# A change to a kernel

A Trainium2 kernel in raw Bass for eight cores. Each change is traced through the code before it is run; then its result is given, and at the end why.

## The inputs

From the reference program:

~~~python
kernel_name = 'mk_macaron_d2_jaxref_r8_9ea596'
~~~

The reference program's inputs, by name, type and shape, before any split over the cores:

~~~text
L0_attn_x: float32 [32, 256, 128]
L0_attn_w_qkv: float32 [384, 128]
L0_attn_w_proj: float32 [128, 128]
L0_attn_b_proj: float32 [128]
L0_ffn_W_r: float32 [128, 128]
L0_ffn_W_k: float32 [128, 128]
L0_ffn_W_v: float32 [128, 128]
L0_ffn_mu_r: float32 [128]
L0_ffn_mu_k: float32 [128]
L1_attn_W_qkv: float32 [128, 3072]
L1_attn_b_qkv: float32 [3072]
L1_attn_W_out: float32 [1024, 128]
L1_attn_b_out: float32 [128]
L1_ffn_weight: float32 [128, 128]
L1_ffn_alpha: float32 [1]
L1_ffn_bias: float32 [128]
~~~

## The kernel

This version passes the check below. Parts that the changes do not touch are left out, as marked.

~~~python
from contextlib import ExitStack
import numpy as np
import concourse.bass as bass
import concourse.mybir as mybir
from concourse.bass_utils import run_bass_kernel_spmd
F32 = mybir.dt.float32
F32R = mybir.dt.float32r
ALU = mybir.AluOpType
ACT = mybir.ActivationFunctionType
AX_X = mybir.AxisListType.X
CORES = 8
BATCH, S, C = 32, 256, 128
NB = BATCH // CORES
P = 128
J = S // P
H, D = 16, 64
# ... lines 17 to 32 left out
DVE_PIECES = (0, 1, 3, 4, 5)
NORM, UPDATE = "dve", "dve"
WARM_GAP, WARM_SHARE = 0.374, 0.02
# ... lines 36 to 43 stand in the diff
        eng.wait_ge(sem, value)
class Pair:
    def __init__(self, n):
        self.n = n
        self.b, self.pr = divmod(n, PAIRS)
        self.slot = n % 2
        self.at = n % SLOTS
# ... lines 51 to 55 left out
def macaron_kernel(nc, x_in, w_qkv0, w_proj0, b_proj0, W_r, W_k, W_v, mu_r, mu_k,
                   W_qkv1, b_qkv1, W_out1, b_out1, w_tern, alpha, bias_tern, pos_t, x_out):
    ctx = ExitStack()
    with ctx:
        def sb(name, shape, dt=F32):
            return ctx.enter_context(nc.sbuf_tensor(name, shape, dt))
        def sem(name):
            return ctx.enter_context(nc.semaphore(name))
        def sems(prefix, names):
            return {n: sem(f"{prefix}_{n}") for n in names.split()}
        x = sb("x", [P, NB, J, C])
        ident, ones = sb("ident", [P, P]), sb("ones", [P, P])
# ... lines 68 to 72 left out
        FR, FK, FV, WQ, WK, WV, WP, TW = range(8)
# ... lines 74 to 92 left out
        nmax0, den0, rden0 = (sb(n, [P, NB, J]) for n in ("nmax0", "den0", "rden0"))
        wqk_hi, wqk_lo = sb("wqk_hi", [P, 2, HD], F32R), sb("wqk_lo", [P, 2, HD], F32R)
        wvo_hi, wvo_lo = sb("wvo_hi", [P, H, C], F32R), sb("wvo_lo", [P, H, C], F32R)
        wout = sb("wout", [P, PAIRS, C])
        bqkv = sb("bqkv", [P, 3, PAIRS])
# ... lines 98 to 112 stand in the diff
        w1_raw = sb("w1_raw", [P, 3 * HD])
        p1 = w1_raw[:, 0:4 * J * S].rearrange("p (s h c q) -> p s h c q", s=2, h=2, c=J)
        banks = [ctx.enter_context(nc.psum_tensor(f"bank{i}", [P, 512], F32)) for i in range(8)]
        def halves(b, w=C):
            return banks[b][:, 0:J * w].rearrange("p (j c) -> p j c", j=J)
        def two(ap):
            return ap.rearrange("p (j c) -> p j c", j=J)
        def in_order(ap):
            return ap.rearrange("c (p j) -> c j p", j=J)
        u = sems("setup", "consts_ready ident_zeroed x_loaded0 x_loaded ffn_w_loaded attn0_w_loaded tern_w_loaded "
# ... lines 123 to 129 stand in the diff
        N_CONSTS = 4
        MU_BANK, FR_BANK, FKV_BANK, ATTN0_BANK, TERN_BANK, BQKV_BANK = 2, 6, 3, 3, 3, 3
        def setup_sync(sp):
            sp.dma_start(x_flat[:, 0, :], xin_v[:, 0, :]).then_inc(u["x_loaded0"], 16)
            for k, w in ((FR, W_r), (FV, W_v)):
                sp.dma_start(w_raw[:, k, :], w).then_inc(u["ffn_w_loaded"], 16)
            sp.dma_start(x_flat[:, 1:NB, :], xin_v[:, 1:NB, :]).then_inc(u["x_loaded"], 16)
            sp.dma_start(w_raw[:, WQ:WV + 1, :], w_qkv0.rearrange("(k p) c -> p k c", p=P)
                         ).then_inc(u["attn0_w_loaded"], 16)
            sp.dma_start(w_raw[:, WP, :], w_proj0).then_inc(u["attn0_w_loaded"], 16)
            sp.dma_start(w_raw[:, TW, :], w_tern).then_inc(u["tern_w_loaded"], 16)
            sp.dma_start(alpha_b[:, :], alpha.rearrange("(o c) -> o c", o=1).to_broadcast([P, 1])
                         ).then_inc(u["tern_w_loaded"], 16)
            for row, b in ((bproj_b, b_proj0), (btern_b, bias_tern), (bout_b, b_out1)):
                sp.dma_start(row[:, :], b.rearrange("(o c) -> o c", o=1).to_broadcast([P, C])
                             ).then_inc(u["bias_loaded"], 16)
            sp.dma_start(bqkv_rows[:, :], b_qkv1.rearrange("(r c) -> r c", c=P)).then_inc(u["attn1_b_loaded"], 16)
            for half in range(2):
# ... lines 148 to 158 stand in the diff
            act.dma_start(w_raw[:, FK, :], W_k).then_inc(u["ffn_w_loaded"], 16)
        def setup_pool(pool):
            pool.memset(ident[:, :], 0.0).then_inc(u["ident_zeroed"], 1)
            pool.wait_ge(u["ident_zeroed"], 1)
            pool.affine_select(out=ident[:, :], in_=ident[:, :], compare_op=ALU.not_equal, fill=1.0, base=0,
                               pattern=[[-1, P]], channel_multiplier=1).then_inc(u["consts_ready"], 1)
            pool.memset(ones[:, :], 1.0).then_inc(u["consts_ready"], 1)
            pool.memset(minus_half[:, :], -0.5).then_inc(u["consts_ready"], 1)
            pool.memset(xT[:, :, 0:1], 0.0).then_inc(u["consts_ready"], 1)
        def zeros_pool(par):
            def run(pool):
                pool.memset(k_ones[:, par].bitcast(F32), 0.0).then_inc(u["attn1_zeroed"], 1)
            return run
        def setup_pe(pe):
            for _ in range(WARM_UP):
                pe.transpose(banks[MU_BANK][:, 0:P], ident[:, :], ident[:, :])
            pe.wait_ge(u["ffn_w_loaded"], 16 * 5)
            pe.transpose(banks[MU_BANK][:, 0:2], mu_rows[:, :], ident[0:2, 0:2]).then_inc(u["mu_ready"], 1)
            pe.transpose(banks[FR_BANK][:, 0:P], w_raw[:, FR, :], ident[:, :]).then_inc(u["ffn_wT_ready"], 1)
            for i, k in enumerate((FK, FV)):
                mm = pe.transpose(banks[FKV_BANK][:, i * P:(i + 1) * P], w_raw[:, k, :], ident[:, :])
# ... lines 180 to 190 stand in the diff
            dve.tensor_scalar(mu[:, 2:4], banks[MU_BANK][:, 0:2], -1.0, 1.0, ALU.mult, ALU.add).then_inc(u["mu_ready"], 1)
            dve.wait_ge(u["mu_ready"], 3)
            dve.wait_ge(u["ffn_wT_ready"], 1)
            for out, share in ((wT[:, FR, :], mu[:, 0:1]), (wr_prev[:, :], mu[:, 2:3])):
                dve.tensor_scalar(out, banks[FR_BANK][:, 0:P], share, None, ALU.mult).then_inc(u["ffn_w_ready"], 1)
        def setup_act(act):
            act.wait_ge(u["mu_ready"], 3)
            act.wait_ge(u["ffn_wT_ready"], 2)
            for out, share in ((wT[:, FK, :], mu[:, 1:2]), (wk_prev[:, :], mu[:, 3:4])):
                act.activation(out, banks[FKV_BANK][:, 0:P], ACT.Copy, scale=share).then_inc(u["ffn_w_ready"], 1)
            act.activation(wT[:, FV, :], banks[FKV_BANK][:, P:2 * P], ACT.Copy, scale=0.25).then_inc(u["ffn_w_ready"], 1)
        N_FFN_W = 5
        def attn0_w_pe(pe):
# ... lines 204 to 206 left out
            for i, k in enumerate((WV, WP)):
                mm = pe.transpose(banks[ATTN0_BANK][:, (i + 1) * P:(i + 2) * P], w_raw[:, k, :], ident[:, :])
            mm.then_inc(u["attn0_wT_ready"], 1)
# ... lines 210 to 214 left out
        def attn0_w_act(act):
            at = banks[ATTN0_BANK]
            act.wait_ge(u["attn0_wT_ready"], 1)
            act.activation(w_A[:, :], at[:, 0:P], ACT.Copy, scale=ATTN0_SCALE).then_inc(u["attn0_w_ready"], 1)
            act.copy(wT[:, WV:WP + 1, :].rearrange("p k c -> p (k c)"), at[:, P:3 * P]).then_inc(u["attn0_w_ready"], 1)
# ... lines 220 to 239 left out
        def tern_turn_pe(pe):
            pe.wait_ge(u["tern_chain"], 7)
            pe.transpose(banks[TERN_BANK][:, 0:P], tern_w[:, :], ident[:, :]).then_inc(u["tern_wT_ready"], 1)
        def tern_turned_act(act):
            act.wait_ge(u["tern_wT_ready"], 1)
            act.activation(wT[:, TW, :], banks[TERN_BANK][:, 0:P], ACT.Copy, scale=0.5).then_inc(u["tern_w_ready"], 1)
# ... lines 246 to 253 left out
        def w1_hi_act(i):
            def run(act):
                cols, (hi, _) = w1_piece(i)
                act.wait_ge(u["attn1_w_loaded"], 16)
                act.copy(hi, w1_raw[:, cols]).then_inc(u["w1_hi"], 1)
            return run
        def w1_lo(i):
            def run(eng):
                cols, (hi, lo) = w1_piece(i)
                eng.wait_ge(u["w1_hi"], i + 1)
                eng.tensor_tensor(lo, w1_raw[:, cols], hi.bitcast(F32), ALU.subtract).then_inc(u["w1_lo"], 1)
            return run
        VO_BANK, HALF_PAIRS = 3, PAIRS // 2
# ... lines 267 to 269 left out
        def vo_turn_pe(half):
            def run(pe):
# ... lines 272 to 276 left out
                for i in range(HALF_PAIRS):
                    at = 2 * HD + (half * HALF_PAIRS + i) * P
                    mm = pe.transpose(banks[VO_BANK][:, i * P:(i + 1) * P], w1_raw[:, at:at + P], ident[:, :])
                mm.then_inc(u["vo_turned"], 1)
# ... lines 281 to 287 left out
        def vo_pe(i):
            def run(pe):
# ... lines 290 to 295 left out
                for k in range(HALF_PAIRS):
                    mm = pe.matmul(banks[VO_BANK][:, k * P:(k + 1) * P], wvT[r, half * HALF_PAIRS + k, :],
                                   wout[r, half * HALF_PAIRS + k, :], start=True, stop=True)
                mm.then_inc(u["vo_ready"], 1)
# ... lines 300 to 313 left out
        def v_ones_pool(pool):
            pool.memset(v1[:, :, :, C:VW], 1.0).then_inc(u["v_ones"], 1)
        def bqkv_pe(pe):
            pe.wait_ge(u["tern_w_ready"], 1)
            pe.wait_ge(u["attn1_b_loaded"], 16 * 4)
            pe.transpose(banks[BQKV_BANK][:, 0:3 * PAIRS], bqkv_rows[:, :],
                         ident[0:3 * PAIRS, 0:3 * PAIRS]).then_inc(u["bqkv_T_ready"], 1)
# ... lines 321 to 324 left out
        def bv_rows_pe(pe):
            pe.wait_ge(u["bqk_ready"], 1)
            for i in range(PAIRS):
                mm = pe.matmul(banks[BQKV_BANK][:, P:2 * P], bqkv[:, 2, i:i + 1].to_broadcast([P, P]), wout[:, i, :],
                               start=(i == 0), stop=(i == PAIRS - 1))
            mm.then_inc(u["bv_rows_ready"], 1)
        def bout_dve(dve):
            dve.wait_ge(u["bias_loaded"], 16 * 3)
            dve.wait_ge(u["bv_rows_ready"], 1)
            dve.tensor_tensor(bout_b[:, :], bout_b[:, :], banks[BQKV_BANK][:, P:2 * P],
                              ALU.add).then_inc(u["bout_ready"], 1)
# ... lines 336 to 346 left out
        def ln_deviation(pool, q, s):
            pool.wait_ge(q["moments"], J * (s + 1))
            pool.tensor_scalar(var_eps[:, s, :], moments[:, s, :, 1], EPS, None, ALU.add).then_inc(q["var_ready"], 1)
# ... lines 350 to 359 left out
        def turn_tokens(pe, q, s, out):
            for j in range(J):
                pe.wait_ge(q["xn_ready"], J * s + j + 1)
                mm = pe.transpose(out[:, j, :], xn[:, s, j, :], ident[:, :])
# ... lines 364 to 374 left out
        def ffn_layer(at, q, before):
# ... lines 376 to 382 left out
            def pe(eng, step, s):
# ... lines 384 to 392 left out
                elif step == "gates":
                    if shared(s, at):
                        eng.wait_ge(q["relu_ready"], s + 1)
                    for j in range(J):
                        eng.matmul(two(bank_b(s, at))[:, j, :], xT[:, s, 1 + j::J], wT[:, FR, :], start=True, stop=False)
                        mm = eng.matmul(two(bank_b(s, at))[:, j, :], xT[:, s, j:S:J], wr_prev[:, :], start=False, stop=True)
                    mm.then_inc(q["r_ready"], 1)
                elif step == "values":
                    eng.wait_ge(q["kact_ready"], s + 1)
                    for j in range(J):
                        mm = eng.matmul(two(bank_a(s, at))[:, j, :], kact[:, s, j::J], wT[:, FV, :], start=True, stop=True)
# ... lines 404 to 453 left out
        def attn0_layer(at, q, before):
# ... lines 455 to 459 left out
            def pe(eng, step, s):
                A, B = CHAIN_BANKS[s][at]
# ... lines 462 to 469 left out
                elif step == "values":
                    for c in range(J):
                        mm = eng.matmul(two(bank_a(s, at))[:, c, :], xT[:, s, 1 + c * P:1 + (c + 1) * P], wT[:, WV, :],
                                        start=True, stop=True)
                    mm.then_inc(q["v_ready"], 1)
                elif step == "scores":
# ... lines 476 to 478 left out
                    for j in range(J):
                        mm = eng.matmul(halves(B, S)[:, j, :], xA[:, s, j * P:(j + 1) * P], xT[:, s, 1:1 + S],
                                        start=True, stop=True)
                    mm.then_inc(q["s_ready"], 1)
                elif step == "mix":
# ... lines 484 to 486 left out
                    for j in range(J):
                        eng.wait_ge(q["share_ready"], J * s + j + 1)
                        for c in range(J):
                            mm = eng.matmul(halves(A, S)[:, c, j * P:(j + 1) * P],
                                            prob[:, s, j * S + c * P:j * S + (c + 1) * P],
                                            shares[:, s, j * C:(j + 1) * C], start=True, stop=True)
                    mm.then_inc(q["mix_ready"], 1)
                elif step == "weigh":
                    eng.wait_ge(q["mixed"], s + 1)
                    for c in range(J):
                        mm = eng.matmul(bank_b(s, at), v0[:, s, c * P:(c + 1) * P], mixed[:, s, c * S:(c + 1) * S],
                                        start=(c == 0), stop=(c == J - 1))
                    mm.then_inc(q["y_ready"], 1)
            def act(eng, step, s):
                A, B = CHAIN_BANKS[s][at]
                if step == "turned":
                    eng.wait_ge(q["t_ready"], s + 1)
                    eng.copy(in_order(xT[:, s, 1:1 + S]), two(bank_a(s, at))).then_inc(q["xT_ready"], 1)
                elif step == "queries":
# ... lines 506 to 508 left out
                    eng.copy(xA[:, s, :], bank_b(s, at)).then_inc(q["xA_copied"], 1)
                elif step == "values":
                    eng.wait_ge(q["v_ready"], s + 1)
                    eng.copy(v0[:, s, :], bank_a(s, at)).then_inc(q["v_copied"], 1)
                elif step in ("exp 0", "exp 1"):
                    j = int(step[-1])
                    eng.wait_ge(q["max_ready"], s + 1)
                    eng.activation(prob[:, s, j * S:(j + 1) * S], halves(B, S)[:, j, :], ACT.Exp,
                                   bias=nmax0[:, s, j:j + 1], accum_out=den0[:, s, j:j + 1]).then_inc(q["exp_ready"], 1)
                elif step == "mixed":
                    eng.wait_ge(q["mix_ready"], s + 1)
                    eng.copy(mixed[:, s, :], banks[A][:, :]).then_inc(q["mixed"], 1)
            def dve(eng, step, s):
# ... lines 522 to 539 left out
                elif step == "update":
                    eng.wait_ge(q["y_ready"], s + 1)
                    eng.wait_ge(q["bias_added"], s + 1)
                    eng.tensor_tensor(x_flat[:, s, :], x_flat[:, s, :], bank_b(s, at), ALU.add).then_inc(q["updated"], 1)
# ... lines 544 to 554 left out
        def turn_x(pe, s, out):
            for j in range(J):
                mm = pe.transpose(out[:, j, :], x[:, s, j, :], ident[:, :])
            return mm
        def tern_update(dve, q, s, y):
# ... lines 560 to 562 left out
            for j in range(J):
                dve.scalar_tensor_tensor(out=x[:, s, j, :], in0=y[:, j, :], scalar=rstd[:, s, j:j + 1],
                                         in1=x[:, s, j, :], op0=ALU.mult, op1=ALU.add).then_inc(q["updated"], 1)
        def tern_layer(at, q, before):
# ... lines 567 to 569 left out
            def pe(eng, step, s):
# ... lines 571 to 574 left out
                elif step == "project":
# ... lines 576 to 578 left out
                    for j in range(J):
                        mm = eng.matmul(two(bank_b(s, at))[:, j, :], xT[:, s, 1 + j * P:1 + (j + 1) * P], wT[:, TW, :],
                                        start=True, stop=True)
                    mm.then_inc(q["y_ready"], 1)
            def act(eng, step, s):
                eng.wait_ge(q["t_ready"], s + 1)
                eng.copy(xT[:, s, 1:1 + S], bank_a(s, at)).then_inc(q["xT_ready"], 1)
# ... lines 586 to 603 left out
        def split_layer(at, q, before):
# ... lines 605 to 608 left out
            def act(eng, step, s):
                eng.wait_ge(q["t_ready"], s + 1)
                eng.copy(x_hi[:, s, :], bank_a(s, at)).then_inc(q["x_hi_ready"], 1)
# ... lines 612 to 636 left out
        layer_sems = (f_a, a_b, f_c, t_d, s_e)
        layers = (ffn_layer(0, f_a, None), attn0_layer(1, a_b, f_a), ffn_layer(2, f_c, a_b), tern_layer(3, t_d, f_c),
                  split_layer(4, s_e, t_d))
# ... lines 640 to 646 stand in the diff
        Q_BANK, K_BANK, MAX_BANK, MISC, S_BANK = 0, 1, 2, 3, (4, 5)
        def apart(t):
            return t.n >= APART_FROM
# ... lines 650 to 668 left out
        def misc_before(t, place):
            at = [use[:2] for use in MISC_USES].index((t.pr, place)) + len(MISC_USES) * t.b
            for before in range(at - 1, -1, -1):
                b, k = divmod(before, len(MISC_USES))
                _, _, what, part, back = MISC_USES[k]
                if in_misc(what, b - back):
                    return what, part, b - back
# ... lines 676 to 690 stand in the diff
            if name in ("misc 0", "misc 1"):
                use = misc_use(t, int(name[-1]))
                if engine == "dve":
                    return bool(use) and use[0] == "tern project"
                return bool(use) and (engine == "pe" or use[0] != "tern project")
            if name in ("finish", "deviation", "bias"):
# ... lines 697 to 711 left out
        def done(engine, name, n):
            return part_end.get((engine, name, n), NEVER) + HOPS[engine] if n >= 0 else 0.0
# ... lines 714 to 738 left out
        def part_ready(engine, name, t):
# ... lines 740 to 770 left out
            if name == "maxima 0" and engine == "pe":
                return max(done("sp", "cross", n), done("sp", "place", n) + PLACED,
                           done("act", "turned maxima", n - 1))
            if name == "maxima 1" and engine == "pe":
                return done("dve", "maxima 0", n)
            if engine == "dve" and name[:6] == "maxima":
                return max(done("pe", name, n), done("pe", "turn maxima", n - 2))
# ... lines 778 to 789 stand in the diff
                           done("pe", "weigh odd" if name[-1] == "1" else "weigh even", n - 2))
            if name == "weigh even":
                free_at = done("dve", "even", n - 1) if n > APART_FROM else odd_done(n - 1)
                return max(done("act", "exp 0", n), free_at, ended.get((VO, VO_GROUPS), NEVER),
                           misc_done("act", ("values", J * (t.pr // PG) + J - 1, b)))
            if name == "weigh odd":
                free_at = odd_done(n - 1) if apart(t) else done("dve", "even", n)
# ... lines 797 to 805 left out
            if name == "divide odd":
                b_2, pr_2 = divmod(n - b - 2, PAIRS - 1)
                return max(done("dve", "odd", n), done("pool", "add odd", b_2 * PAIRS + pr_2))
            return done("act", "divide odd", n)
        ATTN0_W, TERN_W, SPLITS, BIASES, ZEROS, VO = range(NB, NB + 6)
        PARTS = [("pe", "maxima 0", "maxima 1", "turn maxima"), ("pe", "weigh even", "weigh odd"),
                 ("pe", "misc 0", "misc 1"), ("pe", "scores 0", "scores 1"), ("pe", "keys"), ("pe", "queries"),
                 ("act", "misc 0", "misc 1"), ("act", "divide odd"), ("act", "exp 0", "exp 1"), ("act", "turned maxima"),
                 ("act", "split queries"), ("act", "split keys"),
# ... lines 815 to 821 stand in the diff
        chain_plan.append([(0, *planned) for planned in (
            ("pe", attn0_w_pe, 0.45), ("act", attn0_w_act, 0.66))])
        chain_plan.append([(0, *planned) for planned in (
            ("dve", tern_abs_dve, 0.3), ("pe", tern_sum_pe, 0.11), ("dve", tern_w_dve, 2.0),
            ("pe", tern_turn_pe, 0.11), ("act", tern_turned_act, 0.3),
            ("pool", late_setup_pool, 0.6))])
        chain_plan.append([(i, *planned) for i in range(PIECES) for planned in (
            ("act", w1_hi_act(i), 0.59),
            ("dve", w1_lo(i), 0.75, SIDE) if i in DVE_PIECES else ("pool", w1_lo(i), 1.3, SIDE))])
        chain_plan.append([(0, *planned) for planned in (
            ("pe", bqkv_pe, 0.1), ("act", bqkv_act, 0.2), ("pe", bv_rows_pe, 1.8), ("dve", bout_dve, 0.3))])
        chain_plan.append([(par, "pool", zeros_pool(par), 1.8) for par in range(2)] + [(2, "pool", v_ones_pool, 0.3)])
        chain_plan.append([(0, *planned) for half in range(2) for planned in (
            ("pe", vo_turn_pe(half), 0.45), ("act", vo_turned_act(half), 0.59))] + [
            (1 + i, *planned) for i in range(VO_GROUPS) for planned in (
                ("pe", vo_pe(i), 1.2), ("act", vo_hi_act(i), 0.59), ("dve", vo_lo_dve(i), 0.72))])
        for engine, *names in PARTS:
            chain_plan.append([(n, engine, name, part_us(engine, name, Pair(n))) for n in range(LAST_STEP + 1)
                               for name in names if has_part(engine, name, Pair(n))])
        END = len(layers) - 1
        after = {(0, 1, "queries"): [(ATTN0_W, 0)], (0, 3, "project"): [(TERN_W, 0)],
# ... lines 843 to 846 left out
        place, last = [0] * CHAINS, [None] * CHAINS
# ... lines 848 to 851 left out
        def could_begin(s):
# ... lines 853 to 859 left out
            if (s, layer, step) == (0, 0, "keys"):
                begin = max(begin, FIRST_WEIGHTS)
            for chain, at in after.get((s, layer, step), ()):
                begin = max(begin, ended.get((chain, at), NEVER) + HOPS["dve"])
            return begin
        IN_STEP = dict(pe=("maxima 0", "weigh odd", "misc 0", "maxima 1", "scores 0", "scores 1", "keys", "queries",
# ... lines 866 to 872 stand in the diff
                return RANK[s], s - LOOP
            return layer + STAGE.get(step, 0), IN_STEP[engine].index(step)
        while any(place[s] < len(chain_plan[s]) for s in range(CHAINS)):
            begins = {s: could_begin(s) for s in range(CHAINS) if place[s] < len(chain_plan[s])}
            soonest = min(begins, key=begins.get)
            engine = chain_plan[soonest][place[soonest]][1]
# ... lines 879 to 896 left out
        at, seen = 0.0, False
# ... lines 898 to 919 left out
        def wait_o_read(eng, t, par):
            if par == 0 or t.pr == PAIRS - 1:
                wait(eng, q["x_added"], (added(t.n) if par else added(t.n - 1) + J) if t.n >= 0 else 0)
            else:
                wait(eng, q["odd_divided"], J * (t.n - t.b) + J if t.n >= 0 else 0)
        def attn1_pe(eng):
            def project(t, z):
                if t.pr == 0:
                    eng.wait_ge(s_e["x_lo_ready"], t.b + 1)
                if t.n == 0:
                    eng.wait_ge(u["w1_lo"], PIECES)
                wait(eng, q["k_sum_ready"] if z else q["q_lo_ready"], t.n)
                cols = slice(t.pr * P, (t.pr + 1) * P)
                out = banks[K_BANK if z else Q_BANK][:, 0:S]
                eng.matmul(out, wqk_hi[:, z, cols], x_hi[:, t.b, :], start=True, stop=False)
                eng.matmul(out, wqk_hi[:, z, cols], x_lo[:, t.b, :], start=False, stop=False)
                eng.matmul(out, wqk_lo[:, z, cols], x_hi[:, t.b, :], start=False,
                           stop=True).then_inc(q["k_ready"] if z else q["q_ready"], 1)
# ... lines 938 to 949 stand in the diff
                    mm = eng.matmul(halves(MAX_BANK, S)[:, j, :], q_twice[:, par, t.at, j * P:(j + 1) * P],
                                    k_parts[:, par, t.at, :], start=True, stop=True)
# ... lines 952 to 965 stand in the diff
                    out = halves(S_BANK[par], S)[:, c, :]
                    eng.matmul(out, k_parts[:, par, t.at, keys], q_twice[:, par, t.at, :], start=True, stop=False)
                    mm = eng.matmul(out, k_ones[:, par, t.at, keys], q_rest[:, par, t.at, :], start=False, stop=True)
                mm.then_inc(q["scores_ready"], 1)
            def weigh(t, par):
                if t.n == 0 and par == 0:
                    eng.wait_ge(s_e["x_lo_ready"], 2)
                    eng.wait_ge(u["v_ones"], 1)
# ... lines 974 to 984 left out
                for j in range(J):
                    for c in range(J):
                        mm = eng.matmul(o_head(t, par)[:, j, :], p1[:, t.slot, par, c, j * P:(j + 1) * P],
                                        v1[:, c, 2 * t.pr + par, :], start=(c == 0), stop=(c == J - 1))
                mm.then_inc(q["pv_ready"], 1)
            def misc(t, place):
# ... lines 991 to 1014 left out
                elif what == "tern turn":
# ... lines 1016 to 1018 left out
                    for j in range(J):
                        eng.wait_ge(q["x_added"], added((b + 1) * PAIRS - 1) - (J - 1 - j))
                        mm = eng.transpose(halves(MISC)[:, j, :], x[:, b, j, :], ident[:, :])
                    mm.then_inc(t_f["t_ready"], 1)
                else:
                    eng.wait_ge(t_f["xT_ready"], b + 1)
                    for j in range(J):
                        mm = eng.matmul(halves(MISC)[:, j, :], xT[:, b, 1 + j * P:1 + (j + 1) * P], wT[:, TW, :],
                                        start=True, stop=True)
                    mm.then_inc(t_f["y_ready"], 1)
# ... lines 1029 to 1046 left out
        def wait_halves_placed(eng, t):
            if t.exists:
                eng.wait_ge(crossed[t.at], 32 * (t.n // SLOTS + 1))
                eng.wait_ge(placed[t.at], 32 * (t.n // SLOTS + 1))
        def attn1_act(eng):
            def exp(t, par):
                eng.wait_ge(q["scores_ready"], 2 * t.n + par + 1)
                wait(eng, q["pv_ready"], 2 * (t.n - 2) + par + 1)
                eng.activation(p1[:, t.slot, par, :, :], halves(S_BANK[par], S), ACT.Exp,
                               scale=ATTN1_SCALE).then_inc(q["exp_ready"], 1)
            def misc(t, place):
                what, part, b = misc_use(t, place)
                if what == "values":
                    g, j = divmod(part, J)
                    eng.wait_ge(q["v_ready"], b * VG + part + 1)
                    wait(eng, q["pv_ready"], (b - 1) * H + (g + 1) * HG)
                    eng.copy(v1[:, j, g * HG:(g + 1) * HG, 0:C],
                             banks[MISC][:, :].rearrange("p (h c) -> p h c", c=C)).then_inc(q["v_copied"], 1)
                else:
                    eng.wait_ge(t_f["t_ready"], b + 1)
                    eng.copy(xT[:, b, 1:1 + S], banks[MISC][:, 0:S]).then_inc(t_f["xT_ready"], 1)
            def divide_odd(t):
                eng.wait_ge(q["rden_ready"], 2 * (t.n + 1))
                k = t.n - t.b
                wait(eng, q["odd_added"], k - 1)
                for j in range(J):
                    eng.activation(o_odd[:, k % 2, j, :], o_head(t, 1)[:, j, 0:C], ACT.Copy,
                                   scale=rden1[:, t.slot, 1, j:j + 1]).then_inc(q["odd_divided"], 1)
# ... lines 1075 to 1082 stand in the diff
                    exp(t, int(name[-1]))
                elif name == "divide odd":
                    divide_odd(t)
                elif name == "split keys":
                    eng.wait_ge(q["k_sum_ready"], t.n + 1)
                    wait_halves_placed(eng, t.back(2))
                    eng.copy(k_hi[:, t.slot], k_sum[:, t.slot, :]).then_inc(q["k_hi_ready"], 1)
                elif name == "split queries":
# ... lines 1091 to 1094 left out
                    eng.activation(q_hi[:, t.slot], banks[Q_BANK][:, 0:S], ACT.Identity,
                                   bias=bqk[:, 0, t.pr:t.pr + 1]).then_inc(q["q_hi_ready"], 1)
            return part
        def attn1_dve(eng):
            def divide(t, par):
                start = added(t.n - 1) + J * par
                if par and on_dve(t, par):
                    eng.wait_ge(q["odd_added"], (PAIRS - 1) * (t.b + 1))
                    eng.wait_ge(q["x_added"], start)
                    eng.tensor_tensor(x[:, t.b], x[:, t.b], odd_sum[:, t.b % 2], ALU.add).then_inc(q["x_added"], 1)
                    start += 1
                eng.wait_ge(q["pv_ready"], 2 * t.n + par + 1)
                if par:
                    wait(eng, q["odd_divided"], J * (t.n - t.b - 1))
                eng.reciprocal(rden1[:, t.slot, par, :], o_head(t, par)[:, :, C]).then_inc(q["rden_ready"], 1)
# ... lines 1110 to 1112 left out
                wait(eng, q["x_added"], start)
                for j in range(J):
                    eng.scalar_tensor_tensor(out=x[:, t.b, j, :], in0=o_head(t, par)[:, j, 0:C],
                                             scalar=rden1[:, t.slot, par, j:j + 1], in1=x[:, t.b, j, :],
                                             op0=ALU.mult, op1=ALU.add).then_inc(q["x_added"], 1)
            def finish(b):
                for j in range(J):
                    eng.wait_ge(q["x_added"], added((b + 1) * PAIRS - 1) - (J - 1 - j))
                    eng.bn_stats(stats[:, b, j, :], x[:, b, j, :]).then_inc(t_f["stats"], 1)
                ln_moments(eng, t_f, b)
# ... lines 1123 to 1129 stand in the diff
                    reduce(t, int(name[-1]))
                elif name == "rest of queries":
                    eng.wait_ge(q["q_hi_ready"], t.n + 1)
                    eng.scalar_tensor_tensor(out=q_lo[:, t.slot], in0=banks[Q_BANK][:, 0:S],
                                             scalar=bqk[:, 0, t.pr:t.pr + 1], in1=q_hi[:, t.slot].bitcast(F32),
                                             op0=ALU.add, op1=ALU.subtract).then_inc(q["q_lo_ready"], 1)
                elif name == "misc 0":
                    tern_update(eng, t_f, t.b - 1, halves(MISC))
                elif name == "sums":
# ... lines 1139 to 1142 left out
                    wait(eng, q["k_lo_ready"], t.n - 1)
                    wait(eng, q["k_hi_ready"], t.n - 1)
                    eng.scalar_tensor_tensor(out=k_sum[:, t.slot, :], in0=banks[K_BANK][:, 0:S],
                                             scalar=bqk[:, 1, t.pr:t.pr + 1], in1=pos[:, :], op0=ALU.add,
                                             op1=ALU.add).then_inc(q["k_sum_ready"], 1)
# ... lines 1148 to 1156 left out
        def attn1_pool(eng):
            def part(name, t):
# ... lines 1159 to 1163 left out
                elif name == "add odd":
                    k = t.n - t.b
                    eng.wait_ge(q["odd_divided"], J * (k + 1))
                    if t.pr == 0:
                        eng.wait_ge(u["bout_ready"], 1)
                        wait(eng, q["x_added"], added((t.b - 1) * PAIRS - 1) if t.b > 1 else 0)
                    else:
                        eng.wait_ge(q["odd_added"], k)
                    eng.tensor_tensor(odd_sum[:, t.b % 2], o_odd[:, k % 2],
                                      odd_sum[:, t.b % 2] if t.pr else bout_b[:, :].unsqueeze(1).to_broadcast([P, J, C]),
                                      ALU.add).then_inc(q["odd_added"], 1)
# ... lines 1175 to 1181 left out
                    eng.wait_ge(t_f["bias_added"], t.b)
            return part
        def attn1_sync(eng):
# ... lines 1185 to 1215 stand in the diff
                    eng.dma_start(xout_v[:, b, :], x_flat[:, b, :]).then_inc(stored, 16)
            return part
        block = ctx.enter_context(nc.Block())
        @block.sync
        def _(sp):
            setup_sync(sp)
            run_chains(sp, "sp", attn1_sync(sp))
            sp.wait_ge(stored, 16 * NB)
# ... lines 1224 to 1228 left out
        def _(pe):
            pe.wait_ge(u["consts_ready"], N_CONSTS)
# ... lines 1231 to 1252 left out
def build_program(arrays):
    nc = bass.Bass("TRN2", target_bir_lowering=False)
    args = [nc.dram_tensor(name, shape, dt, kind="ExternalInput").ap() for name, shape, dt in arrays]
    args.append(nc.dram_tensor("out", (NB, S, C), F32, kind="ExternalOutput").ap())
# ... lines 1257 to 1266 left out
~~~

## The check

Each version is built for the chip and then run in the instruction-level simulator with its race detector on. The run must end, and the outputs must be finite and agree with the reference within bounds. A version can fail by a data race, a semaphore race, a deadlock, NaN or inf, wrong values, a read of memory that it has not written, or a refusal by the build. The simulator fills memory that was never written with NaN and refuses most reads of bytes that still belong to an earlier tile.

## Change 1, to the kernel above

~~~diff
--- before.py
+++ after.py
@@ -36,8 +36,10 @@
 AWAY = 1
 SIDE = True
 SLOTS = 4
+M_ROWS = 66
+M_ROW = (64, 0)
 PLACED = 0.249
-STAGES = (0.0, 0.65, 0.96, 1.15, -0.39, 0.38, 1.99, 0.63, 0.96, 2.78, 3.0, 1.96, 2.1, 2.65, 4.88, 5.0, 5.32, 5.8, 5.0, 6.0, 5.92, 5.84, 6.55, 6.74)
+STAGES = (0.0, 0.65, 0.96, 1.15, -0.39, 0.38, 1.99, 0.63, 0.96, 2.78, 3.0, 1.96, 2.1, 4.88, 5.0, 5.32, 5.8, 5.0, 6.0, 5.92, 5.84, 6.55, 6.74)
 APART_FROM = 8
 def wait(eng, sem, value):
     if value > 0:
@@ -98,15 +100,15 @@
         bqk = bqkv[:, 0:2]
         pos = sb("pos", [P, S])
         x_hi, x_lo = sb("x_hi", [P, NB, S], F32R), sb("x_lo", [P, NB, S], F32R)
-        qk_parts = sb("qk_parts", [P, 2, 4, SLOTS, S], F32R)
-        q_twice, k_ones = qk_parts[:, :, 0], qk_parts[:, :, 1]
-        k_parts, q_rest = qk_parts[:, :, 2], qk_parts[:, :, 3]
+        qk_parts = sb("qk_parts", [P, 2, SLOTS, 4, S], F32R)
+        q_twice, k_ones = qk_parts[:, :, :, 0], qk_parts[:, :, :, 1]
+        k_parts, q_rest = qk_parts[:, :, :, 2], qk_parts[:, :, :, 3]
         halves_of = sb("halves_of", [P, 2, 4, S], F32R)
         q_hi, k_hi, k_lo, q_lo = (halves_of[:, :, i] for i in range(4))
         k_sum = sb("k_sum", [P, 2, S])
         v1 = sb("v1", [P, J, H, VW])
-        nm1 = sb("nm1", [P, 2, 2 * J])
-        m_rows = sb("m_rows", [2 * J, 2, P], F32R)
+        nm1 = sb("nm1", [P, 2, J, M_ROWS], F32R)
+        ident_r = sb("ident_r", [P, P], F32R)
         wvT = v1[:, 0, 0:PAIRS, 0:C]
         rden1 = sb("rden1", [P, 2, 2, J])
         o_odd, odd_sum = sb("o_odd", [P, 2, J, C]), sb("odd_sum", [P, 2, J, C])
@@ -123,7 +125,7 @@
                           "bias_loaded attn1_w_loaded attn1_b_loaded mu_ready ffn_wT_ready ffn_w_ready "
                           "attn0_wT_ready attn0_w_ready tern_abs tern_sum tern_chain tern_wT_ready tern_w_ready "
                           "vo_turned vo_T vo_ready vo_hi vo_lo btern_ready bqkv_T_ready bqk_ready bv_rows_ready bout_ready "
-                          "w1_hi w1_lo attn1_zeroed ones_rows v_ones")
+                          "w1_hi w1_lo attn1_zeroed ident_rounded ones_rows v_ones")
         xin_v = x_in.rearrange("b (p j) c -> p b (j c)", j=J)
         xout_v = x_out.rearrange("b (p j) c -> p b (j c)", j=J)
         x_flat = x[:, :, :, :].rearrange("p b j c -> p b (j c)")
@@ -148,11 +150,11 @@
                 sp.dma_start(pos[half * D:(half + 1) * D, :], pos_t).then_inc(u["attn1_b_loaded"], 16)
             sp.dma_start(wout[:, :, :], W_out1.rearrange("(i p) e -> p i e", p=P)).then_inc(u["attn1_b_loaded"], 16)
             sp.dma_start(w1_raw[:, :], W_qkv1[:, :]).then_inc(u["attn1_w_loaded"], 16)
-            sp.wait_ge(u["attn1_zeroed"], 4)
+            sp.wait_ge(u["attn1_zeroed"], 5)
             sp.wait_ge(u["consts_ready"], N_CONSTS)
             for par, row in ((0, D), (1, 0)):
-                sp.dma_start(k_ones[row:row + 1, par].bitcast(F32).rearrange("o i (h c) -> o (i h) c", c=P),
-                             ones[0:SLOTS * J, :]).then_inc(u["ones_rows"], 16)
+                sp.dma_start(k_ones[row:row + 1, par].bitcast(F32).rearrange("o i (h c) -> (o i) h c", c=P),
+                             ones[0:SLOTS * J, :].rearrange("(i h) c -> i h c", h=J)).then_inc(u["ones_rows"], 16)
         def setup_act_loads(act):
             for row, m in ((0, mu_r), (1, mu_k)):
                 act.dma_start(mu_rows[row:row + 1, :], m.rearrange("(o c) -> o c", o=1)).then_inc(u["ffn_w_loaded"], 16)
@@ -180,11 +182,13 @@
             mm.then_inc(u["ffn_wT_ready"], 1)
         def zeros_dve(dve):
             dve.memset(q_rest[:, 0].bitcast(F32), 0.0).then_inc(u["attn1_zeroed"], 1)
+            dve.memset(nm1[:, :, :, :].bitcast(F32), 0.0).then_inc(u["attn1_zeroed"], 1)
         def zeros_act(act):
             act.wait_ge(u["consts_ready"], N_CONSTS)
-            act.activation(q_rest[:, 1].rearrange("p i (h c) -> p (i h) c", c=P),
-                           ones[:, :].unsqueeze(1).to_broadcast([P, SLOTS * J, P]), ACT.Copy,
+            act.activation(q_rest[:, 1].rearrange("p i (h c) -> p i h c", c=P),
+                           ones[:, :].unsqueeze(1).unsqueeze(1).to_broadcast([P, SLOTS, J, P]), ACT.Copy,
                            scale=0.0).then_inc(u["attn1_zeroed"], 1)
+            act.copy(ident_r[:, :], ident[:, :]).then_inc(u["ident_rounded"], 1)
         def setup_dve(dve):
             dve.wait_ge(u["mu_ready"], 1)
             dve.tensor_copy(mu[:, 0:2], banks[MU_BANK][:, 0:2]).then_inc(u["mu_ready"], 1)
@@ -640,7 +644,6 @@
         q = sems("b", "k_ready q_ready q_hi_ready q_lo_ready k_sum_ready k_hi_ready k_lo_ready v_ready v_copied "
                       "max_scored max_ready mT_ready mT_copied scores_ready exp_ready pv_ready rden_ready x_added "
                       "odd_divided odd_added")
-        m_placed = [sem(f"b_m_placed{i}") for i in range(2)]
         crossed = [sem(f"b_crossed{i}") for i in range(SLOTS)]
         placed = [sem(f"b_placed{i}") for i in range(SLOTS)]
         stored = sem("x_stored")
@@ -676,15 +679,15 @@
             return None
         STAGE = dict(zip(("keys", "queries", "sums", "split keys", "split queries", "rest of keys",
                           "rest of queries", "cross", "place", "maxima 0", "maxima 1", "turn maxima", "turned maxima",
-                          "place maxima", "scores 0", "scores 1", "exp 0", "exp 1", "weigh even",
+                          "scores 0", "scores 1", "exp 0", "exp 1", "weigh even",
                           "weigh odd", "even", "odd", "divide odd", "add odd"), STAGES))
         PART_US = {("pe", "maxima"): 0.236, ("pe", "weigh"): 0.9, ("pe", "scores"): 0.475, ("pe", "keys"): 0.354,
-                   ("pe", "queries"): 0.354, ("pe", "turn"): 0.11,
-                   ("act", "exp"): 0.59, ("act", "turned"): 0.27, ("act", "split"): 0.45, ("act", "misc"): 0.59,
+                   ("pe", "queries"): 0.354, ("pe", "turn"): 0.13,
+                   ("act", "exp"): 0.59, ("act", "turned"): 0.8, ("act", "split"): 0.45, ("act", "misc"): 0.59,
                    ("dve", "rest"): 0.48, ("dve", "maxima"): 0.69, ("dve", "even"): 0.9, ("dve", "odd"): 0.15, ("act", "divide"): 0.6, ("pool", "add"): 0.75,
                    ("dve", "finish"): 0.91, ("dve", "sums"): 0.48,
                    ("dve", "tern"): 0.7,
-                   ("pool", "rest"): 0.75, ("pool", "deviation"): 1.05, ("pool", "bias"): 0.75, ("sp", "place"): 1.0, ("sp", "cross"): 1.0,
+                   ("pool", "rest"): 0.75, ("pool", "deviation"): 1.05, ("pool", "bias"): 0.75, ("sp", "place"): 1.3, ("sp", "cross"): 1.36,
                    ("sp", "store"): 0.5}
         MISC_US = {"values": 0.71, "tern turn": 0.25, "tern project": 0.45}
         def has_part(engine, name, t):
@@ -778,12 +781,10 @@
             if name == "turn maxima":
                 return done("dve", "maxima 1", n)
             if name == "turned maxima":
-                return max(done("pe", "turn maxima", n), done("sp", "place maxima", n - 2))
-            if name == "place maxima":
-                return done("act", "turned maxima", n)
+                return max(done("pe", "turn maxima", n), done("pe", "scores 1", n - SLOTS))
             if name[:6] == "scores":
                 first = [] if n else [ended.get((1, END), NEVER) + HOPS["dve"], ended.get((3, AWAY - 1), NEVER) + HOPS["dve"]]
-                return max([done("sp", "place maxima", n),
+                return max([done("act", "turned maxima", n),
                             done("act", "exp" + name[6:], n - 1)] + first)
             if name[:3] == "exp":
                 return max(done("pe", "scores" + name[3:], n),
@@ -815,7 +816,7 @@
                  ("dve", "rest of queries"), ("dve", "maxima 0", "maxima 1"), ("dve", "even", "odd"),
                  ("dve", "misc 0", "finish"), ("dve", "sums"),
                  ("pool", "rest of keys"), ("pool", "add odd"), ("pool", "bias", "deviation"),
-                 ("sp", "cross"), ("sp", "place"), ("sp", "place maxima"), ("sp", "store")]
+                 ("sp", "cross"), ("sp", "place"), ("sp", "store")]
         LOOP = NB + 6
         CHAINS = LOOP + len(PARTS)
         chain_plan = [[(at, *planned) for at, layer in enumerate(layers) for planned in layer["plan"][s]] for s in range(NB)]
@@ -866,7 +867,7 @@
                            "turn maxima", "misc 1", "weigh even"),
                        act=("misc 0", "exp 0", "exp 1", "divide odd", "turned maxima", "split queries", "misc 1", "split keys"),
                        dve=("rest of queries", "maxima 0", "maxima 1", "even", "odd", "misc 0", "finish", "sums"),
-                       pool=("rest of keys", "add odd", "bias", "deviation"), sp=("place maxima", "cross", "place", "store"))
+                       pool=("rest of keys", "add odd", "bias", "deviation"), sp=("cross", "place", "store"))
         def order(s):
             layer, engine, step = chain_plan[s][place[s]][:3]
             if s < LOOP:
@@ -938,12 +939,12 @@
             def row_max(t, par):
                 if t.n == 0 and par == 0:
                     eng.wait_ge(u["mu_ready"], 3)
-                    eng.wait_ge(u["attn1_zeroed"], 4)
+                    eng.wait_ge(u["attn1_zeroed"], 5)
                     eng.wait_ge(u["ones_rows"], 16 * 2)
                 if par == 0:
                     eng.wait_ge(crossed[t.at], 32 * (t.n // SLOTS + 1))
                     eng.wait_ge(placed[t.at], 32 * (t.n // SLOTS + 1))
-                    wait(eng, q["mT_copied"], t.n)
+                    wait(eng, q["mT_copied"], 2 * t.n)
                 else:
                     eng.wait_ge(q["max_ready"], 2 * t.n + 1)
                 for j in range(J):
@@ -952,14 +953,18 @@
                 mm.then_inc(q["max_scored"], 1)
             def turn_maxima(t):
                 eng.wait_ge(q["max_ready"], 2 * (t.n + 1))
-                eng.transpose(banks[MAX_BANK][0:2 * J, 0:P], nm1[:, t.slot, :], ident[:, :]).then_inc(q["mT_ready"], 1)
+                if t.n == 0:
+                    eng.wait_ge(u["ident_rounded"], 1)
+                for j in range(J):
+                    mm = eng.matmul(banks[MAX_BANK][0:M_ROWS, j * P:(j + 1) * P], nm1[:, t.slot, j, :], ident_r[:, :],
+                                    start=True, stop=True)
+                mm.then_inc(q["mT_ready"], 1)
             def scores(t, par):
                 if t.n == 0 and par == 0:
                     eng.wait_ge(s_e["x_lo_ready"], 2)
                 elif t.n == 0:
                     eng.wait_ge(layer_sems[AWAY - 1]["updated"], NB)
-                if par == 0:
-                    eng.wait_ge(m_placed[t.slot], 32 * (t.n // 2 + 1))
+                eng.wait_ge(q["mT_copied"], 2 * t.n + par + 1)
                 wait(eng, q["exp_ready"], 2 * t.n + par - 1)
                 for c in range(J):
                     keys = slice(c * P, (c + 1) * P)
@@ -1075,8 +1080,10 @@
             def part(name, t):
                 if name == "turned maxima":
                     eng.wait_ge(q["mT_ready"], t.n + 1)
-                    wait(eng, m_placed[t.slot], 32 * (t.n // 2))
-                    eng.copy(m_rows[:, t.slot, :], banks[MAX_BANK][0:2 * J, 0:P]).then_inc(q["mT_copied"], 1)
+                    wait(eng, q["scores_ready"], 2 * (t.n - SLOTS + 1))
+                    for par, row in enumerate(M_ROW):
+                        eng.copy(q_rest[row:row + 1, par, t.at, :],
+                                 banks[MAX_BANK][row:row + 1, 0:S]).then_inc(q["mT_copied"], 1)
                 elif name in ("misc 0", "misc 1"):
                     misc(t, int(name[-1]))
                 elif name in ("exp 0", "exp 1"):
@@ -1123,7 +1130,7 @@
             def reduce(t, par):
                 eng.wait_ge(q["max_scored"], 2 * t.n + par + 1)
                 wait(eng, q["mT_ready"], t.n - 1)
-                eng.tensor_reduce(nm1[:, t.slot, par * J:(par + 1) * J], halves(MAX_BANK, S), AX_X, ALU.max,
+                eng.tensor_reduce(nm1[:, t.slot, :, M_ROW[par]], halves(MAX_BANK, S), AX_X, ALU.max,
                                   negate=True).then_inc(q["max_ready"], 1)
             def part(name, t):
                 if name in ("maxima 0", "maxima 1"):
@@ -1185,31 +1192,24 @@
             def part(name, t):
                 if name == "cross":
                     if t.n == 0:
-                        eng.wait_ge(u["attn1_zeroed"], 4)
+                        eng.wait_ge(u["attn1_zeroed"], 5)
                     eng.wait_ge(q["q_hi_ready"], t.n + 1)
                     eng.wait_ge(q["k_hi_ready"], t.n + 1)
                     wait(eng, q["scores_ready"], 2 * (t.n - SLOTS + 1))
                     for par in range(2):
                         r, o = HALF[par], HALF[1 - par]
-                        eng.dma_start(qk_parts[o, par, 0:3:2, t.at, :].bitcast(F32),
+                        eng.dma_start(qk_parts[o, par, t.at, 0:3:2, :].bitcast(F32),
                                       halves_of[r, t.slot, 0:2, :].bitcast(F32)).then_inc(crossed[t.at], 16)
                 elif name == "place":
                     eng.wait_ge(q["q_lo_ready"], t.n + 1)
                     eng.wait_ge(q["k_lo_ready"], t.n + 1)
                     if t.n == 0:
-                        eng.wait_ge(u["attn1_zeroed"], 4)
+                        eng.wait_ge(u["attn1_zeroed"], 5)
                     wait(eng, q["scores_ready"], 2 * (t.n - SLOTS + 1))
                     for par in range(2):
                         r = HALF[par]
-                        eng.dma_start(qk_parts[r, par, :, t.at, :].bitcast(F32),
-                                      halves_of[r, t.slot, :, :].bitcast(F32)).then_inc(placed[t.at], 16)
-                elif name == "place maxima":
-                    eng.wait_ge(q["mT_copied"], t.n + 1)
-                    for par, row in ((0, D), (1, 0)):
-                        eng.dma_start(q_rest[row:row + 1, par, t.at, :].bitcast(F32)
-                                      .rearrange("o (j p) -> o j p", j=J),
-                                      m_rows[par * J:(par + 1) * J, t.slot, :].bitcast(F32)
-                                      ).then_inc(m_placed[t.slot], 16)
+                        eng.dma_start(qk_parts[r, par, t.at].rearrange("p i c -> p (i c)").bitcast(F32),
+                                      halves_of[r, t.slot].rearrange("p i c -> p (i c)").bitcast(F32)).then_inc(placed[t.at], 16)
                 elif name == "store":
                     b = t.b - 1
                     eng.wait_ge(t_f["updated"], J * (b + 1))
~~~

### Trace

**Step 1. Hunks in order.**
- Constants: `M_ROWS = 66` and `M_ROW = (64, 0)` are new. `STAGES` loses one number.
- Buffers: `qk_parts` becomes `[P, 2, SLOTS, 4, S]`, and its four views index the fourth dim. `nm1` becomes `[P, 2, J, M_ROWS]` in F32R. `m_rows` goes and `ident_r` comes.
- Semaphores: `ident_rounded` is added and `m_placed` is removed. Waits on `attn1_zeroed` go from 4 to 5.
- Setup: the ones-row DMA is reshaped, DVE gains a memset of `nm1`, the ACT zeroing gets a 4-D pattern, and ACT gains a copy into `ident_r`.
- Planner: "place maxima" is gone from `STAGE`, `PARTS`, `IN_STEP` and `part_ready`, and some durations change.
- PE: `row_max` waits on `mT_copied` at 2n, `turn_maxima` becomes two matmuls, and `scores` waits on `mT_copied`.
- ACT: "turned maxima" writes `q_rest` directly in two copies.
- DVE: `reduce` writes a strided column of `nm1`.
- SP: cross and place use the new index order, and the "place maxima" DMAs are removed.

**Step 2. Stage table.** The names are keys, queries, sums, split keys, split queries, rest of keys, rest of queries, cross, place, maxima 0, maxima 1, turn, turned, scores ×2, exp ×2, weigh ×2, even, odd, divide odd and add odd, 23 in all. `STAGES` after the change also holds 23 numbers, the removed 2.65 being the old "place maxima" entry. `zip` stays aligned.

**Step 3. Layout of `qk_parts`.** Does every writer follow the new order? Place writes `qk_parts[r, par, t.at]`, flattened to 64 × 1024, from `halves_of[r, t.slot]`, also 64 × 1024. The part order gives q_twice=q_hi, k_ones=k_hi, k_parts=k_lo and q_rest=q_lo, as before. Cross writes `qk_parts[o, par, t.at, 0:3:2, :]`, that is parts 0 and 2, from `halves_of[r, t.slot, 0:2]`, which is q_hi and k_hi. The PE slices such as `k_parts[:, par, t.at, :]` still have 256 columns. In `(i c)` the stride of i is exactly S, so the merge is valid. Partitions stay in dim 0 for both.

**Step 4. Ones rows.** `k_ones[row:row+1, par]` is [1, 4, 256] with slot step 4·256 = 1024 elements. The old merge `(i h)` would no longer be uniform. The new form `"o i (h c) -> (o i) h c"` gives [4, 2, 128], and the source `ones[0:8]` gives [4, 2, 128] too. The concern is that `(o i)` folds the partition dim of size 1 into a free dim, so the leading step is 1024 elements while a partition row is 8192. By flat addressing the four entries land at row `row`, slots 0 to 3, which is the wanted place. The Trainium skill says an SBUF operand takes its partition from dim 0 and warns about later dims that step partitions. Here no dim steps a partition at all, but dim 0 steps inside one. How the builder emits this is not printed, so it remains a risk of refusal or misaddressing. The written bytes are the intended ones if the pattern is read flat. The source is all 1.0, so any pairing order is harmless.

**Step 5. Zeroing count.** `attn1_zeroed` receives pool par 0 and par 1 (2), DVE `q_rest[:, 0]` and `nm1` (2), and ACT `q_rest[:, 1]` (1), total 5. All printed waits say 5, in setup_sync, row_max, cross and place. Full arrival is required, so mixed incrementers are unambiguous. The ACT broadcast [P,4,2,128] matches the output `p i h c`, three free dims.

**Step 6. Maxima, writing.** For n=0, par 0, DVE waits `max_scored >= 1` and writes `nm1[:, 0, :, 64]`, shape [P, 2], matching the reduced [P, J, S]. Par 1 writes column 0. Does the memset land first? PE's `row_max` at n=0 waits for `attn1_zeroed` 5 before `max_scored` rises, so the reduce is ordered after it. For n=2 the slot is reused, and `wait(eng, q["mT_ready"], 1)` shows only that pair 0's turning has been read, which is exactly the previous user of slot 0. At n=31 slot 1 waits for 30, covering pair 29. The output is F32R, a max rather than a sum. No accumulation precision is lost, although the builder's rule for this dtype is not printed.

**Step 7. Turning.** PE waits `max_ready >= 2(n+1)`, then computes nm1ᵀ·ident_r into rows 0:66, columns j·128. Row 64 holds negated maxima of par 0, row 0 those of par 1, and other rows are zero. The stationary is 66 columns and the moving 128, output 256 columns in one 2 KiB bank. Each matmul is a closed group, so the second's `first_mm` clears only bits, and data of the first half remains. `ident_r` is written by ACT after `consts_ready`, and PE waits `ident_rounded` at n=0. Both DVE reads of MAX_BANK finished before `max_ready`, so no bank collision appears.

**Step 8. Turned copies.** ACT waits `mT_ready >= n+1`, then copies row 64 to `q_rest[64:65, 0, t.at]` and row 0 to `q_rest[0:1, 1, t.at]`, 256 columns each. Input and output partitions agree, starting at 64 and 0. Par 0 uses row D=64 of k_ones and par 1 row 0, the same rows as the ones DMA. The column order j·128+p matches the old `(j p)`. Can it overwrite what PE still reads? For n=4 the wait is `scores_ready >= 2`, both parities of pair 0. For n=31 it is 56, pair 27. Do these bytes meet place? Place touches `q_rest` only in `HALF[par]`, rows 0–63 for par 0 and 64–127 for par 1, while the maxima rows are in the other half. Cross touches parts 0 and 2 only. The initial zeros are ordered through PE's wait for 5, then `mT_ready`.

**Step 9. Consumers.** `mT_copied` rises by 2 per pair. Scores par 0 waits 2n+1, met by the first copy, and par 1 waits 2n+2. ACT is the only incrementer and is FIFO. `row_max` of pair n waits 2n, so MAX_BANK is not rewritten while ACT reads. The old `m_placed` waits are all gone with their increments: scores, turned and place maxima. The printed code keeps no other user.

**Step 10. Deadlock.** Turned maxima n now needs turn n and scores n−4, and `part_ready` lists both. Scores need turned n and exp n−1, listed as well. The planner emits parts by these edges, so no order contrary to a wait is formed. The ones DMA waits for the zeroing and not for anything after it. Where ACT's `zeros_act` is called is left out, but it only needs `consts_ready`.

**Step 11. Values and space.** The maximum was rounded to F32R before too, in `m_rows`. Rounding shifts numerator and denominator alike, since `v1`'s ones column uses the same exponentials. Space changes by +1024 for `nm1`, −1024 for `m_rows` and +512 for `ident_r`, a small growth.

**Step 12. Weighing.** No race, count or value fault follows from the printed lines. The riskiest new access is ACT's direct write into `q_rest`, closed by `wait(eng, q["scores_ready"], 2 * (t.n - SLOTS + 1))` and by `eng.wait_ge(q["mT_copied"], 2 * t.n + par + 1)`. What remains open is the build's view of `(o i)` in the ones DMA and of the F32R reduce. The forecast is a pass, with refusal or misplacement there as the main alternative.

Verdict before the run: it passes the check (chance of passing: 73 in 100).

### Result

The version was refused by the build.

~~~text
AssertionError: Cannot rearrange SBTensorHandle or PSumTensorHandle across different partitions
  line 1257, in build_program: macaron_kernel(nc, *args)
  line 1219, in macaron_kernel: @block.sync
  line 1221, in _: setup_sync(sp)
  line 156, in setup_sync: sp.dma_start(k_ones[row:row + 1, par].bitcast(F32).rearrange("o i (h c) -> (o i) h c", c=P),
~~~

## Trying a fix

Step 4 named this risk: line 156's `(o i)` folds partition dim `o` into a free dim, which the builder refuses. The source's `(i h)` also splits partitions. One DMA per slot keeps `o` leading and needs neither; eight DMAs make `ones_rows` reach 16 * 2 * SLOTS, so `row_max` must wait for that.

~~~diff
--- before.py
+++ after.py
@@ -154,6 +154,7 @@
             sp.wait_ge(u["consts_ready"], N_CONSTS)
             for par, row in ((0, D), (1, 0)):
-                sp.dma_start(k_ones[row:row + 1, par].bitcast(F32).rearrange("o i (h c) -> (o i) h c", c=P),
-                             ones[0:SLOTS * J, :].rearrange("(i h) c -> i h c", h=J)).then_inc(u["ones_rows"], 16)
+                for i in range(SLOTS):
+                    sp.dma_start(k_ones[row:row + 1, par, i, :].bitcast(F32).rearrange("o (h c) -> o h c", c=P),
+                                 ones[i * J:(i + 1) * J, :]).then_inc(u["ones_rows"], 16)
         def setup_act_loads(act):
             for row, m in ((0, mu_r), (1, mu_k)):
@@ -941,5 +942,5 @@
                     eng.wait_ge(u["mu_ready"], 3)
                     eng.wait_ge(u["attn1_zeroed"], 5)
-                    eng.wait_ge(u["ones_rows"], 16 * 2)
+                    eng.wait_ge(u["ones_rows"], 16 * 2 * SLOTS)
                 if par == 0:
                     eng.wait_ge(crossed[t.at], 32 * (t.n // SLOTS + 1))
~~~

Each destination is now one partition viewed as [1, 2, 128] against a [2, 128] source, the form that the removed "place maxima" DMAs used and passed with. The wait at 128 counts all eight DMAs. The new risks are a left-out wait on `ones_rows` with the old count, and a later refusal or value fault that this one hid, such as the F32R reduce into `nm1`. Neither is indicated by the printed lines, so a pass is likely. Chance of passing: 82 in 100.

The patched version passed the check.

The run confirms that one DMA per slot is accepted, that a wait at 128 fits the eight increments of `ones_rows`, and, in the simulator and not on a chip, that the outputs are right. The patch cures the fault and keeps the new layout; it gives up only filling each ones row with one DMA. The changed source form and the raised wait were not tested alone.

## Why change 1 failed

The deciding rule is the builder's own, given by its message: a view of an SBUF handle may not be rearranged across partitions, and size 1 earns no exemption. Before the change `"o i (h c) -> o (i h) c"` kept `o` alone in front. With the new slot step of 1024 elements, `i` and `h` no longer merge evenly, which prompted the rewrite.

On a chip. The build refuses this version, so no program exists and nothing reaches a chip.

The trace in hindsight. Step 4 went wrong. It saw the fold, named refusal as a risk, and still leaned on flat addressing: "The written bytes are the intended ones if the pattern is read flat." The Trainium skill's SBUF page says, for operands of the compute engines, that partitions come from dim 0 alone, which must step exactly one row, and its DMA page says that a DMA too takes the partition from dim 0 only. The trace's own figures, a leading step of 1024 against a partition row of 8192, do not fit that form. Those facts weighed against a pass.

Step 4's remark that any pairing order is harmless, because the source is all 1.0, is true of the values. It does not make a view legal, and the step did not weigh that the source's partition axis was regrouped as well. Its sentence "Here no dim steps a partition at all" is false of the source view, where `i` steps two partitions and `h` steps one. Step 12 then left the view open and forecast a pass. The other open point, the F32R output of `tensor_reduce`, was no fault for the check: the patched version keeps it and passes. Steps 5 and 11 hold in their counts.

To carry over. When a buffer's layout change forces a DMA view to be rewritten, check for each SBUF operand that the partition axis stays alone in dim 0 through every rearrange, even when its size is 1.
